# A change to a kernel

A Trainium2 kernel in raw Bass. Each change is traced through the code before it is run; then its result is given, and at the end why.

## The inputs

From the reference program:

~~~python
kernel_name = 'mk_macaron_d1_jaxref_r4_83dea8'
~~~

The reference program's inputs, by name, type and shape:

~~~text
L0_attn_x: float32 [4, 512, 512]
L0_attn_qkv_w: float32 [16, 48]
L0_attn_conv_w0: float32 [8, 1, 3, 3]
L0_attn_conv_b0: float32 [8]
L0_attn_conv_w1: float32 [8, 1, 3, 3]
L0_attn_conv_b1: float32 [8]
L0_attn_proj_w: float32 [16, 16]
L0_attn_proj_b: float32 [16]
L0_attn_ln_w: float32 [16]
L0_attn_ln_b: float32 [16]
L0_ffn_w12: float32 [8, 512, 512]
L0_ffn_w3: float32 [8, 512, 256]
L0_ffn_router_w: float32 [8, 512]
L0_ffn_expert_bias: float32 [8]
L0_ffn_sw1: float32 [2048, 512]
L0_ffn_sw2: float32 [2048, 512]
L0_ffn_sw3: float32 [512, 2048]
~~~

## The kernel

This version passes the check below. Parts that the changes do not touch are left out, as marked.

~~~python
from contextlib import ExitStack
import concourse.bass as bass
from concourse import mybir
ALU = mybir.AluOpType
ACT = mybir.ActivationFunctionType
AX = mybir.AxisListType
F32 = mybir.dt.float32
BF16 = mybir.dt.bfloat16
I32 = mybir.dt.int32
P = 128
EPS = 1e-5
class Count:
    def __init__(self, sem):
        self.sem = sem
# ... lines 15 to 28 left out
def macaron(nc, x, wall, rwT, ebias, qkvw, projw, projb, convw, convb, lnw, lnb, out):
    ROWS, D = x.shape
    NDC = D // P
    E = rwT.shape[1]
    NU = (wall.shape[0] - 1) // 2
    WW = wall.shape[2]
    HC = 256
    KT = HC // P
    NT = ROWS // P
    IMG = 512
    TI = IMG // P
    IMAGES = ROWS // IMG
    NB = (2 * ROWS + E * (P - 1)) // P
    C = qkvw.shape[0]
    H = C // 2
    WL = 8
    NTOK = WL * WL
    PL = NTOK * H
    HALVES = 2 * IMAGES
# ... lines 48 to 52 left out
    UNIT = NU * KT
    UNITS = 2 * IMAGES
    SLOTS_ALL = UNITS * UNIT
    ROUTED_AT = (UNIT + 7, 7 * UNIT + 4)
    assert W3OFF + KT * D == WW and NB == 39 and UNIT == 16 and NU == E and NT == 16
# ... lines 58 to 68 left out
    with ctx:
# ... lines 70 to 110 left out
        conv_tmp = sb("conv_tmp", [P, WL * (WL - 1) * H])
# ... lines 112 to 116 left out
        def S(name):
            if name not in sems:
                sems[name] = Count(ctx.enter_context(nc.semaphore(name)))
            return sems[name]
# ... lines 121 to 130 left out
        def words(at, n, dt=F32):
            a = region[:, at:at + n]
            return a if dt == F32 else a.bitcast(dt)
        def T(q):
            return rows[:, q, :]
# ... lines 136 to 145 left out
        logit3 = T(8)[:, D // 2:D // 2 + 8 * 3 * E].rearrange("p (t e) -> p t e", t=8)
# ... lines 147 to 157 left out
        def chunk(s):
            return order_of(s // UNIT)[s % UNIT // KT]
# ... lines 160 to 163 left out
        for ex in range(E):
            at = 2 * ex + 3 if ex < E - 1 else UNIT + 4
# ... lines 166 to 177 left out
        def raw_wait(e, kind, n):
            if n >= NU:
                e.wait_ge(S(f"expert_loaded{n - NU}").sem, 16)
            elif kind != "down":
# ... lines 182 to 225 left out
        def load_gu(e, s):
            u, m = s // UNIT, s % UNIT // KT + 2
            w = order_of(u)[m]
            if u == 1:
                e.wait_ge(S(f"split_stored{w % 2}").sem, 16 * NU // 2)
            e.wait_ge(S("h_u").sem, s + 1)
            e.dma_start(wb[:, w % 2, :, 0:GU], wsplit[w, :, :, 0:GU]).then_inc(S(f"gu_loaded{w % 2}").sem, 16)
        def load_down(e, s):
            u, m = s // UNIT, s % UNIT // KT + 2
            w = order_of(u)[m]
            e.wait_ge(S("h_d").sem, 4 * (s + 1))
            e.dma_start(wb[:, w % 2, :, GU:WW], wsplit[w, :, :, GU:WW]).then_inc(S(f"down_loaded{w % 2}").sem, 16)
        def reload_after(s):
            return s >= UNIT and s % 2 == 1 and s % UNIT < UNIT - 2 * KT
        def tile_slot(n):
            return TILE_SLOT[n]
        def row_of(n):
            t = n % NT
            return slice(t * P, (t + 1) * P)
        def crossed(e, n):
            e.wait_ge(S(f"p_xt{n % 4}").sem, 16 * (n // 4 + 1))
        def kept(e, n):
            e.wait_ge(S(f"p_kept{n % 4}").sem, 16 * (n // 4 + 1))
        class Prep:
            def __init__(self, n):
                self.n, self.f, self.i, self.tt = n, n // NT, n % NT // TI, n % TI
                self.j = n - NT
# ... lines 253 to 258 stand in the diff
                self.xr = T(base + self.q) if self.f else T((0, 1, 2, 3, 6, 7)[n % 6])
# ... lines 260 to 266 stand in the diff
                last = self.n - (4 if self.j >= 4 or self.n < 6 else 2)
                if self.low_rows and self.j < 4:
                    evacuated(e, 3)
                elif last >= 0:
                    e.wait_ge(S("p_third").sem, last + 1)
                    kept(e, last)
                    crossed(e, last)
            def sp_load(self, e):
                n = self.n
                if not self.f:
                    if n >= 6:
                        e.wait_ge(S("side_made").sem, piece("third", n - 6))
                    e.dma_start(self.xr, x[row_of(n), :]).then_inc(S(f"x_loaded{n % 6}").sem, 16)
                    return
                if self.tt == 0:
                    e.wait_ge(S("t_stored").sem, HALF_MOVES * (2 * self.i + 2))
                if self.low_rows:
                    evacuated(e, 3 + self.i)
                self.parts_free(e)
                e.dma_start(self.xr, x1d[row_of(n), :]).then_inc(S(f"p_rows{self.tt}").sem, 16)
                if self.j >= 4:
                    e.wait_ge(S("side_made").sem, piece("third", n - 4))
                e.dma_start(self.xc, attd[row_of(n), :]).then_inc(S(f"p_rows{self.tt}").sem, 16)
            def sp_store(self, e):
# ... lines 291 to 293 left out
            def sp_cross(self, e):
# ... lines 295 to 300 left out
                if self.f and self.tt == 0 and self.i < IMAGES - 1:
                    e.wait_ge(S("h_u").sem, UNIT * (self.i + 2 + 1))
# ... lines 303 to 338 left out
                if self.f:
                    e.wait_ge(S(f"p_x2st{self.tt}").sem, 16 * (self.j // 4 + 1))
                e.activation(self.parts[:, 0:D], self.xc, ACT.Copy).then_inc(S("p_hi").sem, 1)
            def vec_low(self, e):
                e.wait_ge(S("p_hi").sem, self.n + 1)
                e.tensor_tensor(self.parts[:, D:2 * D], self.xc, self.parts[:, 0:D], ALU.subtract).then_inc(S("p_lo").sem, 1)
            def vec_rest(self, e):
                e.wait_ge(S("p_hi").sem, self.n + 1)
                if self.low_by_vec:
                    e.wait_ge(S("p_lo").sem, self.n + 1)
                e.tensor_tensor(self.xc, self.xc, self.parts[:, 0:D], ALU.subtract).then_inc(S("p_rest").sem, 1)
            def act_low(self, e):
                e.wait_ge(S("p_rest").sem, self.n + 1)
                e.activation(self.parts[:, D:2 * D], self.xc, ACT.Copy).then_inc(S("p_lo").sem, 1)
            def vec_third(self, e):
                e.wait_ge(S("p_rest").sem, self.n + 1)
                e.wait_ge(S("p_lo").sem, self.n + 1)
                e.tensor_tensor(self.third, self.xc, self.parts[:, D:2 * D], ALU.subtract).then_inc(S("p_third").sem, 1)
            def pe_third(self, e, ps):
                if self.n == 0:
                    e.wait_ge(S("identb_ready").sem, 1)
                e.wait_ge(S("p_third").sem, self.n + 1)
                for c in range(NDC):
                    cols = slice(c * P, (c + 1) * P)
# ... lines 363 to 369 stand in the diff
                if self.n == 0:
                    e.wait_ge(S("router_parts").sem, 1)
                crossed(e, self.n)
                e.wait_ge(S("side_read").sem, piece("third", self.n))
                for c in range(NDC):
                    for k, part in enumerate((self.to[:, 0, c, self.cols], self.to[:, 1, c, self.cols], self.xT3[:, c * P:(c + 1) * P])):
                        m = e.matmul(ps[:, 0:3 * E], part, rw3[:, c].rearrange("p k e -> p (k e)"),
                                     start=(c == 0 and k == 0), stop=(c == NDC - 1 and k == 2))
                m.then_inc(S("side_made").sem, 1)
            def act_logits(self, e, ps):
                if self.n >= 8:
                    e.wait_ge(S("p_logit").sem, self.n // 4 - 1)
                e.activation(logit3[:, self.n % 8, :], ps[:, 0:3 * E], ACT.Copy).then_inc(S("side_read").sem, 1)
        def vec_logits(e, g):
            e.wait_ge(S("side_read").sem, piece("logits", 4 * g + 3))
            four = slice(4 * (g % 2), 4 * (g % 2) + 4)
            at = 4 * g % NT
            e.tensor_reduce(scores[:, at:at + 4, :], logit3[:, four, :].rearrange("p t (k e) -> p t e k", k=3), AX.X,
                            ALU.add).then_inc(S("p_logit").sem, 1)
        def vec_router(e):
            e.wait_ge(S("router_loaded").sem, 16)
            for k in range(3):
                if k:
                    e.wait_ge(S("router_part").sem, 2 * k - 1)
                    e.tensor_tensor(rw[:], rw[:], rw3[:, :, k - 1, :], ALU.subtract).then_inc(S("router_part").sem, 1)
                    e.wait_ge(S("router_part").sem, 2 * k)
                e.tensor_copy(rw3[:, :, k, :], rw[:]).then_inc(S("router_part" if k < 2 else "router_parts").sem, 1)
        def row_stats(e, o, row, q, name):
            o.sync()
            o.do(e.bn_stats(stats[:, q, :], row))
            o.sync()
            o.do(e.bn_aggr(mv[:, q, :], stats[:, q, :]))
            o.sync()
            e.tensor_scalar(mv[:, q, 1:2], mv[:, q, 1:2], EPS, None, ALU.add).then_inc(S(name).sem, 1)
        def pool_root(e, q, var, root, n):
            e.wait_ge(S(var).sem, n + 1)
            e.tensor_tensor(rstd[:, q, :], mv[:, q, 1:2], nhalf[:], ALU.pow).then_inc(S(root).sem, 1)
        EVACS = [(UNIT, 0, x, x1p, False), (ROUTED_AT[0], 1, x, x1p, False), (2 * UNIT, 1, x1p, x1d, True),
                 (3 * UNIT, 2, x1p, x1d, True), (4 * UNIT, 3, x1p, x1d, True), (5 * UNIT, 0, x2d, x2p, False),
                 (6 * UNIT, 1, x2d, x2p, False), (7 * UNIT, 2, x2d, x2p, False), (ROUTED_AT[1], 3, x2d, x2p, False),
                 (8 * UNIT, 3, None, out, False)]
        EV_AT = [ev[0] for ev in EVACS]
        EV_STORED = [16 * (v + 1 + sum(ev[4] for ev in EVACS[:v + 1])) for v in range(len(EVACS))]
        EV_LOAD = [at - 5 for at in EV_AT]
        EV_LOAD[0], EV_LOAD[1], EV_LOAD[2], EV_LOAD[5], EV_LOAD[6], EV_LOAD[8] = (
            UNIT - 2, EV_AT[1] - 4, EV_AT[2] - 2, EV_AT[5] - 4, EV_AT[6] - 3, EV_AT[8] - 3)
        LAST = len(EVACS) - 1
        class Evac:
            def __init__(self, v):
                self.v = v
                self.end, self.i, self.src, self.dst, self.ln = EVACS[v]
                self.k = sum(ev[4] for ev in EVACS[:v])
            def tile(self, tt):
                return T((5, 8, 2, 6)[tt] if self.v == LAST else tt)
            def rows(self, tt):
                return slice(self.i * IMG + tt * P, self.i * IMG + (tt + 1) * P)
            def sp_load(self, e):
                v = self.v
                if v == 0:
                    e.wait_ge(S("side_made").sem, piece("third", NT - 1))
                elif v in (2, 3):
                    combined(e, NT // 2 * (v - 1))
                else:
                    evacuated(e, v - 1)
                if 4 <= v < 8:
                    for n in range(NT + 4 * (v - 4) + 2, NT + 4 * (v - 3)):
                        kept(e, n)
                        crossed(e, n)
                        e.wait_ge(S("side_made").sem, piece("third", n))
                for tt in range(TI):
                    e.dma_start(T(tt), self.src[self.rows(tt), :]).then_inc(S(f"ev_x{tt}").sem, 16)
            def vec_sum(self, e, o):
                v = self.v
                for tt in range(TI):
                    t = self.tile(tt)
                    if v == LAST:
                        e.wait_ge(S("c_sum").sem, 2 * NT - TI + tt + 1)
# ... lines 447 to 451 left out
                if self.ln:
                    for tt in range(TI):
                        e.wait_ge(S("ev").sem, 4 * v + tt + 1)
                        row_stats(e, o, T(tt), 4 + tt, "ev_var")
            def pool_rstd(self, e):
                for tt in range(TI):
                    pool_root(e, 4 + tt, "ev_var", "ev_rstd", 4 * self.k + tt)
            def vec_norm(self, e):
                for tt in range(TI):
                    e.wait_ge(S("ev_rstd").sem, 4 * self.k + tt + 1)
                    e.wait_ge(S(f"ev_stored{tt}").sem, EV_STORED[self.v] - 16)
                    e.tensor_scalar(T(tt), T(tt), mv[:, 4 + tt, 0:1], rstd[:, 4 + tt, :], ALU.subtract,
                                    ALU.mult).then_inc(S("ev_ln").sem, 1)
            def sp_store(self, e):
                for tt in range(TI):
                    e.wait_ge(S("ev").sem, 4 * self.v + tt + 1)
                    e.dma_start(self.dst[self.rows(tt), :], self.tile(tt)).then_inc(S(f"ev_stored{tt}").sem, 16)
            def sp_store_ln(self, e):
                for tt in range(TI):
                    e.wait_ge(S("ev_ln").sem, 4 * self.k + tt + 1)
                    e.dma_start(xln2[self.rows(tt), :], T(tt)).then_inc(S(f"ev_stored{tt}").sem, 16)
        def evacuated(e, v):
            for tt in range(TI):
                e.wait_ge(S(f"ev_stored{tt}").sem, EV_STORED[v])
        WAYS = 3
        KEPT = 2 * NT - TI
        def combine_stores(m):
            return 2 if m < TI else 1 if m < KEPT else 0
        def stored_value(m):
            return 16 * sum(combine_stores(k) for k in range(m % WAYS, m + 1, WAYS))
# ... lines 482 to 484 left out
        class Combine:
            def __init__(self, m):
                self.m, self.f, self.q = m, m // NT, m % WAYS
                self.t = m % NT
                self.i = self.t // TI
                self.ln = m < TI
                self.a, self.b, self.r = (T(3 * self.q + k) for k in range(3))
                if m == 2 * NT - 1:
                    self.r = T(6)
# ... lines 494 to 498 left out
            def free(self, e):
# ... lines 500 to 502 left out
                elif self.m == 2 * NT - 1:
# ... lines 504 to 551 left out
        CHOSEN, WEIGHTS, PLACED = 19, 6, 41
        def advance(routing, n):
            for _ in range(n):
                next(routing)
        def pe_ranks(e, f, ps):
# ... lines 557 to 559 left out
            e.matmul(ps[:, P:P + NT * E], ones[:], msum, start=True, stop=True,
                     skip_group_check=True).then_inc(S("side_made").sem, 1)
        def act_ranks(e, f, ps):
            e.activation(ranked, ps[:, 0:2 * P], ACT.Copy).then_inc(S("side_read").sem, 1)
        def vec_list(e, o, f, k):
# ... lines 565 to 567 left out
            e.wait_ge(S("side_made").sem, piece("list", f, 0) if k else piece("ranks", f))
# ... lines 569 to 580 left out
        def pe_list(e, f, k, ps):
# ... lines 582 to 584 left out
            m.then_inc(S("side_made").sem, 1)
        def vec_idx(e, o, f):
            e.wait_ge(S("side_read").sem, piece("list", f, 1))
# ... lines 588 to 592 left out
        def route(e, o, f):
            at = 0
            small = []
            for shape in ((NT, E),) * 6 + ((NT + 1, E),) + ((NT, 1),) * 6 + ((E, 1),) * 2 + ((NB, E), (NB, 1)):
# ... lines 597 to 599 left out
                small.append(a.rearrange("p (a b) -> p a b", a=shape[0]) if shape[1] > 1 else a)
# ... lines 601 to 658 left out
            e.wait_ge(S("side_read").sem, piece("ranks", f))
# ... lines 660 to 699 left out
        def bias_product(e, ps):
            e.wait_ge(c_in.sem, CONSTS)
            e.matmul(ps[0:1, 0:64], cbcol[0:64, :], projf[0:64, :], start=True, stop=True).then_inc(S("side_made").sem, 1)
# ... lines 703 to 708 left out
        def attention_constants(e, o):
# ... lines 710 to 721 left out
            e.wait_ge(S("side_read").sem, piece("bias", 0))
# ... lines 723 to 726 left out
            o.do(e.tensor_tensor(wproj[:, :, 1, :], wproj[:, :, 0, :], lw[:][:, None, :].to_broadcast(full), ALU.mult))
            b4 = brow.rearrange("p (g t s c) -> p g t s c", g=4, t=4, s=2)
            yield from centre(b4[0:1, 0, :, 0, :], pbf[0:1, :].rearrange("p (t c) -> p t c", t=4), 1, mean4[0:1, :])
            o.do(e.tensor_tensor(b4[0:1, 0, :, 1, :], b4[0:1, 0, :, 0, :],
                                 lw[0:1, :][:, None, :].to_broadcast([1, 4, C]), ALU.mult))
            o.sync()
            yield
            for g in range(1, 4):
                o.do(e.tensor_copy(brow[0:1, g * P:(g + 1) * P], brow[0:1, 0:P]))
            o.sync()
            yield
            src = brow
            for q in range(3):
                o.do(e.tensor_copy(bpart[q][0:1, :], src[0:1, :]))
                o.sync()
                yield
                if q < 2:
                    o.do(e.tensor_tensor(brest[0:1, :], src[0:1, :], bpart[q][0:1, :], ALU.subtract))
                    o.sync()
                    yield
                    src = brest
            e.engine_nop().then_inc(S("bias_parts").sem, 1)
            yield
        HALF_MOVES = 16 * 8
# ... lines 751 to 757 stand in the diff
        NORM_SLOT = [b + 2 for b in B_SLOT[:-1]] + [B_SLOT[-1] + 2]
        OUT_AT = [((n + 2, 0), (n + 2, 1)) for n in NORM_SLOT[:-1]] + [((NORM_SLOT[-1] + 1, 4), (NORM_SLOT[-1] + 1, 5))]
# ... lines 760 to 783 stand in the diff
        SUM_SLOT = [TILE[4 * g + 3][LOGITS][0] + 1 for g in range(2 * IMAGES)]
        LIST_SLOT = [s + 4 for s in ROUTE_SLOT]
# ... lines 786 to 792 stand in the diff
            d, b, end = D_SLOT[h], B_SLOT[h], h == HALVES - 1
            PIECES += [(d - 2, m, "turn", h, m) for m in range(2)]
            PIECES += [((d - 2, 2), (d - 2, 5), (d - 1, 2), (d - 1, 5))[k] + ("qkv", h, k) for k in range(PAIRS)]
            PIECES += [(b, 4 + m, "back", h, m) for m in range(2)]
            PIECES += [(b + 1, 1 + 2 * k, "proj", h, k) for k in range(2)]
            PIECES += [OUT_AT[h][m] + ("out", h, m) for m in range(2)]
        PIECES.sort(key=lambda p: p[:2])
        PIECE_NO = {p[2:]: k for k, p in enumerate(PIECES)}
        def pieces_at(s, pos):
            return [(k, p[2:]) for k, p in enumerate(PIECES) if p[:2] == (s, pos)]
        def piece(kind, n, m=0):
            return PIECE_NO[kind, n, m] + 1
        def both(k):
            return k >= 0 and PIECES[k][2] in ("qkv", "proj")
        def pieces_before(s):
            return sum(p[0] < s for p in PIECES)
        WORKS = [("scores", 0, x) for x in range(4)] + [("max", 0, 0)] + [("scores", 1, x) for x in range(4)] + [
            ("max", 1, 0), ("sums", 0, 0)] + [("values", 0, x) for x in range(4)] + [("sums", 1, 0)] + [
            ("values", 1, x) for x in range(4)] + [("merge", 0, 0)]
        SHARE = {"scores": (1.3, 3.5), "values": (1.4, 3.6), "max": (1.5,), "sums": (0.7, 1.3), "merge": (2.8,)}
        PE_SHARE = {"third": 0.3, "logits": 0.5, "turn": 0.7, "qkv": 0.7, "back": 0.7, "proj": 1.2, "out": 0.7}
        def share(w):
            kind, r, x = w
# ... lines 816 to 822 stand in the diff
        COMBINE_SLOT = [ROUTED_AT[0] + 1 + 2 * (m // 3) + m % 3 // 2 for m in range(8)]
        COMBINE_SLOT += [2 * UNIT + 3 + m for m in range(8)]
        COMBINE_SLOT += [ROUTED_AT[1] + 2 * (m // 3) + m % 3 // 2 for m in range(NT)]
        WORK_SLOT = []
        for h, (d, b) in enumerate(zip(D_SLOT, B_SLOT)):
            left = [spare(h, s) for s in range(d, b)]
            rate = sum(left) / sum(share(w) for w in WORKS)
            at, room, done = d, left[0], 0.0
            WORK_SLOT.append({})
            for w in WORKS:
                cost = share(w) * rate
                while done + cost / 2 > room and at < b - 1:
                    at += 1
                    room += left[at - d]
                done += cost
                WORK_SLOT[-1][w] = at
        EXP_SLOT = [[at["max", r, 0] + 1 for r in range(2)] for at in WORK_SLOT]
        CONV_SLOT = EXP_SLOT
        def works_at(h, s):
            return [w for w in WORKS if WORK_SLOT[h][w] == s]
        class Half:
            def __init__(self, h):
                self.h, self.b = h, h // 2
                q = h % 2
# ... lines 847 to 863 left out
            def sp_load(self, e):
# ... lines 865 to 867 left out
                else:
                    e.wait_ge(S("side_made").sem, piece("out", h - 2, 1))
# ... lines 870 to 876 left out
            def sp_reload(self, e):
                e.wait_ge(S("side_made").sem, piece("qkv", min(self.h + 1, HALVES - 1), PAIRS - 1))
# ... lines 879 to 881 left out
            def sp_store(self, e):
                e.wait_ge(S("side_read").sem, piece("out", self.h, 1))
# ... lines 884 to 886 left out
            def pe_turn(self, e, m, ps):
# ... lines 888 to 892 left out
                mm.then_inc(S("side_made").sem, 1)
            def act_turn(self, e, m, ps):
                if m == 0:
                    if self.h >= 2:
                        e.wait_ge(S("t_out").sem, self.h - 1)
                    elif self.h == 0:
                        e.wait_ge(S("x3_kept").sem, 16)
                e.activation(self.tok[:, m * 512:(m + 1) * 512], ps[:], ACT.Copy).then_inc(S("side_read").sem, 1)
            def pe_qkv(self, e, k, ps):
                e.wait_ge(S("side_read").sem, piece("turn", self.h, k // 2))
# ... lines 903 to 908 left out
                mm.then_inc(S("side_made").sem, 1)
# ... lines 910 to 936 left out
            def vec_work(self, e, o, kind, r, k):
                h = self.h
                two = slice(k * 2 * P // 2, (k + 1) * 2 * P // 2)
                if kind == "scores":
                    if r == 0 and k == 0:
                        e.wait_ge(S("side_read").sem, piece("qkv", h, PAIRS - 1))
# ... lines 943 to 948 left out
                elif kind == "max":
# ... lines 950 to 955 left out
                elif kind == "sums":
# ... lines 957 to 961 left out
                elif kind == "values":
# ... lines 963 to 966 left out
                else:
# ... lines 968 to 972 left out
                    e.wait_ge(S("t_cv").sem, 2 * h + 2)
# ... lines 974 to 983 left out
            def pool_conv(self, e, o, r):
# ... lines 985 to 988 left out
                t = conv_tmp[:].rearrange("p (w b c) -> p w b c", w=WL, b=n)
# ... lines 990 to 993 left out
                for tap, a, b in ((0, slice(1, WL), slice(0, n)), (2, slice(0, n), slice(1, WL))):
# ... lines 995 to 1000 left out
                    else:
                        ins.then_inc(S("t_cv").sem, 1)
            def pe_back(self, e, m, ps):
# ... lines 1004 to 1008 left out
                mm.then_inc(S("side_made").sem, 1)
            def act_back(self, e, m, ps):
                e.activation(self.back[:, m * 512:(m + 1) * 512], ps[:], ACT.Copy).then_inc(S("side_read").sem, 1)
            def pe_proj(self, e, k, ps):
                if self.h == 0 and k == 0:
                    e.wait_ge(S("bias_moved").sem, 96)
                e.wait_ge(S("side_read").sem, piece("back", self.h, k))
# ... lines 1016 to 1024 left out
                mm.then_inc(S("side_made").sem, 1)
# ... lines 1026 to 1038 left out
            def vec_spread(self, e, o):
                e.wait_ge(S("side_read").sem, piece("proj", self.h, 1))
# ... lines 1041 to 1057 left out
            def pe_out(self, e, m, ps):
# ... lines 1059 to 1063 left out
                mm.then_inc(S("side_made").sem, 1)
# ... lines 1065 to 1067 left out
        def preps(s, stage):
            return [Prep(n) for n in range(2 * NT) if TILE[n][stage] == s]
        def combines(s):
            return [Combine(m) for m in range(2 * NT) if COMBINE_SLOT[m] == s]
        def evac_after(s):
            return [Evac(v) for v, at in enumerate(EV_AT) if at == s and s not in ROUTED_AT]
        def evac_ln_at(s):
            return [Evac(v) for v, at in enumerate(EV_AT) if at + 1 == s and EVACS[v][4]]
        at = [R_QKV]
# ... lines 1077 to 1090 left out
        with nc.Block() as blk:
            @blk.sync
            def _(e):
                for n in range(4):
                    Prep(n).sp_load(e)
                def load(dst, src):
                    e.dma_start(dst, src).then_inc(c_in.sem, 16)
                def const_load(k):
# ... lines 1099 to 1103 left out
                    elif 1 <= k <= 8:
                        t = k - 1
                        part = slice(C * t, C * t + C)
                        j = t % 4
                        w6 = wqkv[part, :].rearrange("p (a n) -> p a n", a=6)
                        q6 = qkvw.rearrange("p (a c) -> p a c", a=6)
                        e.dma_start(w6[:, 0, j:4 * H:4], q6[:, 0, :], allow_slow_non_contiguous=True).then_inc(c_in.sem, 16)
                        load(w6[:, 1:6, H * j:H * j + H], q6[:, 1:6, :])
                        load(projf[part, C * j:C * j + C], projw)
                    elif k == 9:
                        load(pbf[0:1, :], projb[:, 0:64])
                        load(cbcol, convb)
                def slot(s):
                    for p in preps(s, LOADED):
                        p.sp_load(e)
                    for v in range(LAST):
                        if s == EV_LOAD[v]:
                            Evac(v).sp_load(e)
                    for ev in evac_after(s):
                        ev.sp_store(e)
                    for ev in evac_ln_at(s):
                        ev.sp_store_ln(e)
                    for c in combines(s):
                        c.sp_store(e)
                    for c in combines(s + 1):
                        if c.m % NT >= WAYS:
# ... lines 1130 to 1136 stand in the diff
                        for n in range(4, 6):
                            Prep(n).sp_load(e)
                        for n in range(4):
                            Prep(n).sp_keep(e)
                        load_raw(e, NU)
                    if s == UNIT:
                        for n in range(NT - 4, NT):
                            crossed(e, n)
                        e.wait_ge(S("h_u").sem, UNIT)
                        e.dma_start(xT[0][:], wide(0)).then_inc(S("x_moved").sem, 16)
                        e.dma_start(xT3d, wide(WIDE)).then_inc(S("x3_kept").sem, 16)
                    if s == 2 * UNIT + 1:
                        e.wait_ge(S("x3_kept").sem, 16)
                        e.wait_ge(S("h_u").sem, 2 * UNIT)
                        e.dma_start(xT[1][:], xT3d).then_inc(S("x_moved").sem, 16)
                    if 0 <= s < UNIT and s % 2 == 0:
                        store_split(e, s // 2)
                    for n in raws_at(s):
                        load_raw(e, n)
                    if s >= CONST_SLOT:
                        for k in (2 * (s - CONST_SLOT) - 1, 2 * (s - CONST_SLOT)):
                            const_load(k)
                    if s == BIAS_SLOT + len(BIAS_STEPS):
                        bias_move(e)
                    for h in range(HALVES):
# ... lines 1162 to 1196 left out
            def _(e):
                expert = {}
                e.wait_ge(S("ident_ready").sem, 1)
                def products(ps, s, gu, name, between):
                    w, k, xt = chunk(s), s % 2, XT_READ[s // UNIT]
# ... lines 1202 to 1211 left out
                def down(s, tt):
                    w, k = chunk(s), s % 2
                    first, last = s == 0 or s in EV_AT, s + 1 in EV_AT
                    if first and s:
                        e.wait_ge(S("ev").sem, 4 * EV_AT.index(s) + tt + 1)
                    if s in ROUTED_AT and tt >= 2:
                        e.wait_ge(S("r_yo").sem, NB * (ROUTED_AT.index(s) + 1))
                    for i, (wp, hp) in enumerate(PASSES):
                        at = W3OFF + k * D
                        m = e.matmul(psD[tt][:], hs[:, s % 2, hp, tt * P:(tt + 1) * P], wb[:, w % 2, wp, at:at + D],
                                     start=(first and i == 0), stop=(last and i == 2))
                    m.then_inc(S("h_d").sem, 1)
                def down_ready(s):
                    e.wait_ge(S("h_lo").sem, s + 1)
                    if s % 2 == 0:
                        if s < UNIT:
                            e.wait_ge(S("w_low").sem, split_done("down", chunk(s)))
                        elif s % UNIT >= 2 * KT:
                            q, v = chunk_loaded(s // UNIT, s % UNIT // KT)
                            e.wait_ge(S(f"down_loaded{q}").sem, v)
                def sides(s, pos):
                    for k, (kind, n, m) in pieces_at(s, pos):
# ... lines 1234 to 1236 left out
                        elif k >= 2:
                            e.wait_ge(S("side_read").sem, k - 1)
                        if kind == "third":
                            Prep(n).pe_third(e, ps)
                        elif kind == "logits":
                            Prep(n).pe_logits(e, ps)
                        elif kind == "ranks":
                            pe_ranks(e, n, ps)
                        elif kind == "list":
                            pe_list(e, n, m, ps)
                        elif kind == "bias":
                            bias_product(e, ps)
                        elif kind == "turn":
                            Half(n).pe_turn(e, m, ps)
                        elif kind == "qkv":
                            Half(n).pe_qkv(e, m, ps)
                        elif kind == "back":
                            Half(n).pe_back(e, m, ps)
                        elif kind == "proj":
# ... lines 1256 to 1258 left out
                def slot(s):
                    u = s // UNIT
# ... lines 1261 to 1264 left out
                    if s % UNIT == 0:
# ... lines 1266 to 1269 left out
                    if s % 2 == 0:
                        if s < UNIT:
                            e.wait_ge(S("w_low").sem, split_done("gu" if s else "g", chunk(s)))
                        elif s % UNIT >= 2 * KT:
                            q, v = chunk_loaded(u, s % UNIT // KT)
# ... lines 1275 to 1277 left out
                    elif s:
# ... lines 1279 to 1299 left out
                def flush(s):
                    down_ready(s)
                    for tt in range(TI):
# ... lines 1303 to 1365 left out
            def _(e):
# ... lines 1367 to 1369 left out
                def sides(s, pos):
                    for k, (kind, n, m) in pieces_at(s, pos):
                        ps = side if both(k) else psS[k % 2]
                        e.wait_ge(S("side_made").sem, k + 1)
                        if kind == "third":
                            Prep(n).act_third(e, ps)
                        elif kind == "logits":
                            Prep(n).act_logits(e, ps)
                        elif kind == "ranks":
                            act_ranks(e, n, ps)
                        elif kind == "list":
                            e.activation(lists[:, m, :], ps[:, 0:2 * NB], ACT.Copy).then_inc(S("side_read").sem, 1)
                        elif kind == "bias":
                            e.activation(bprod[0:1, :], ps[0:1, 0:64], ACT.Copy).then_inc(S("side_read").sem, 1)
                        elif kind == "turn":
                            Half(n).act_turn(e, m, ps)
                        elif kind == "qkv":
                            Half(n).act_qkv(e, m, ps)
                        elif kind == "back":
                            Half(n).act_back(e, m, ps)
                        elif kind == "proj":
                            Half(n).act_proj(e, m, ps)
                        else:
                            Half(n).act_out(e, m, ps)
                def slot(s):
                    sides(s, 0)
                    if s >= 0:
                        if s >= 2:
                            e.wait_ge(S("h_lo").sem, s - 1)
                        e.wait_ge(S("h_g").sem, s + 1)
# ... lines 1400 to 1405 stand in the diff
                    if s >= 0:
                        e.wait_ge(S("h_mul").sem, s + 1)
                        if s >= 2:
                            e.wait_ge(S("h_d").sem, 4 * (s - 1))
                        e.activation(hs[:, s % 2, 0, :], sgh[:, s % 2, :], ACT.Copy).then_inc(S("h_hi").sem, 1)
                        if reload_after(s):
                            load_gu(e, s)
                    for p in preps(s, NORMED):
                        if p.by_act:
                            p.act_norm(e)
                    for p in preps(s, HIGH):
# ... lines 1417 to 1424 stand in the diff
                    sides(s, 4)
                    for h in range(HALVES):
                        if s == NORM_SLOT[h]:
                            Half(h).act_root(e)
                        for r in range(2):
                            if s == EXP_SLOT[h][r]:
                                Half(h).act_exp(e, r)
                    sides(s, 5)
                    for f in range(2):
                        if s == SIGMOID_SLOT[f]:
                            e.wait_ge(S("p_logit").sem, 4 * (f + 1))
                            e.activation(scores[:], scores[:], ACT.Sigmoid).then_inc(S("p_sc").sem, 1)
                def routed(f):
                    def hidden(k):
                        e.wait_ge(S("r_h").sem, NB * f + k + 1)
                        if k >= 2:
                            e.wait_ge(S("r_mul").sem, NB * f + k - 1)
                        e.activation(sg[k % 2], psH[k % 2][:, 0:HC], ACT.Silu).then_inc(S("r_silu").sem, 1)
                        e.wait_ge(S("r_mul").sem, NB * f + k + 1)
                        if k >= 2:
                            e.wait_ge(S("r_HT").sem, NB * f + k - 1)
                        e.activation(hb[k % 2][:, 0, :], hf[k % 2], ACT.Copy).then_inc(S("r_hbh").sem, 1)
                    def result(k):
# ... lines 1448 to 1461 left out
            def _(e):
# ... lines 1463 to 1497 left out
                def slot(s):
# ... lines 1499 to 1506 left out
                    for p in preps(s, STATS):
# ... lines 1508 to 1519 left out
                    for h in range(HALVES):
# ... lines 1521 to 1525 left out
                for s in range(START, SLOTS_ALL):
                    if s in ROUTED_AT:
                        f = ROUTED_AT.index(s)
                        for k in range(RX, NB):
                            gather_rows(f, k)
                        for m in range(WAYS):
                            Combine(NT * f + m).pool_gather(e)
                    slot(s)
            @blk.vector
            def _(e):
                o = Own(e, own["dve"])
                e.wait_ge(S("ident_ready").sem, 1)
                routing = [None, None]
                def slot(s):
                    if s >= 0:
                        e.wait_ge(S("h_silu").sem, s + 1)
                        e.wait_ge(S("h_u").sem, s + 1)
                        e.tensor_tensor(sgh[:, s % 2, :], psU[:], sgh[:, s % 2, :], ALU.mult).then_inc(S("h_mul").sem, 1)
                    if s in ROUTED_AT:
                        e.wait_ge(S("h_hi").sem, s + 1)
                        e.tensor_tensor(hs[:, s % 2, 1, :], sgh[:, s % 2, :], hs[:, s % 2, 0, :],
                                        ALU.subtract).then_inc(S("h_lo").sem, 1)
                    for ev in evac_after(s):
                        ev.vec_sum(e, o)
# ... lines 1550 to 1555 stand in the diff
                    for ev in evac_ln_at(s):
                        ev.vec_norm(e)
                    for p in preps(s, STATS):
                        p.vec_stats(e, o)
                    for p in preps(s, NORMED):
                        if TILE[p.n][STATS] == s:
                            p.vec_norm(e)
                    for c in combines(s):
                        c.vec_sum(e, o)
                    for c in combines(s):
                        if c.ln:
                            c.vec_norm(e)
                    for p in preps(s - 1, HIGH):
                        if p.n < 4:
                            p.vec_low(e)
                    if s == 0:
                        vec_router(e)
                    if s >= 0:
# ... lines 1574 to 1592 stand in the diff
                    for f in range(2):
                        k = s - ROUTE_SLOT[f]
                        if k == 0:
                            if f == 0:
# ... lines 1597 to 1603 stand in the diff
                            vec_idx(e, o, f)
                    if s == BIAS_SLOT:
                        routing.append(attention_constants(e, o))
                    if BIAS_SLOT <= s < BIAS_SLOT + len(BIAS_STEPS):
                        advance(routing[2], BIAS_STEPS[s - BIAS_SLOT])
                    for h in range(HALVES):
                        if s == NORM_SLOT[h]:
                            Half(h).vec_spread(e, o)
                    for h in range(HALVES):
                        for kind, r, k in works_at(h, s):
                            Half(h).vec_work(e, o, kind, r, k)
# ... lines 1615 to 1620 stand in the diff
                        e.wait_ge(S("r_silu").sem, NB * f + k + 1)
                        if k >= 2:
                            e.wait_ge(S("r_hbl").sem, NB * f + k - 1)
                        e.tensor_tensor(hf[k % 2], psH[k % 2][:, HC:2 * HC], sg[k % 2], ALU.mult).then_inc(
                            S("r_mul").sem, 1)
                        e.wait_ge(S("r_hbh").sem, NB * f + k + 1)
                        e.tensor_tensor(hb[k % 2][:, 1, :], hf[k % 2], hb[k % 2][:, 0, :],
                                        ALU.subtract).then_inc(S("r_hbl").sem, 1)
                    def hidden_T(k):
                        e.wait_ge(S("r_HT").sem, NB * f + k + 1)
                        if k >= 2:
                            e.wait_ge(S("r_y").sem, NB * f + k - 1)
                        e.tensor_copy(hT[k % 2].rearrange("p a k n -> p (a k n)"), psHT).then_inc(S("r_hT").sem, 1)
                    for k in range(NB):
                        if k:
                            hidden_T(k - 1)
                        hidden(k)
                    hidden_T(NB - 1)
                for s in range(START, SLOTS_ALL):
                    if s in ROUTED_AT:
                        routed(ROUTED_AT.index(s))
                    slot(s)
                Evac(LAST).vec_sum(e, o)
def kernel(L0_attn_x, L0_attn_qkv_w, L0_attn_conv_w0, L0_attn_conv_b0, L0_attn_conv_w1, L0_attn_conv_b1, L0_attn_proj_w,
# ... lines 1645 to 1650 left out
    B, R, D = L0_attn_x.shape
    E = L0_ffn_w12.shape[0]
    NU = L0_ffn_sw1.shape[0] // 256
# ... lines 1654 to 1662 left out
    arrays = {
        "x": A(L0_attn_x).reshape(B * R, D),
        "wall": np.concatenate([np.stack([wsh, wrt], 1).reshape(2 * NU, P, -1), wsh[:1]], 0),
        "rwT": A(L0_ffn_router_w).T,
# ... lines 1667 to 1670 left out
        "convw": np.concatenate([A(L0_attn_conv_w0)[:, 0, 1, :].T, A(L0_attn_conv_w1)[:, 0, :, 1].T], 1),
# ... lines 1672 to 1682 left out
~~~

## The check

Each version is built for the chip and then run in the instruction-level simulator with its race detector on. The run must end, and the outputs must be finite and agree with the reference within bounds. A version can fail by a data race, a semaphore race, a deadlock, NaN or inf, wrong values, a read of memory that it has not written, or a refusal by the build. The simulator fills memory that was never written with NaN and refuses most reads of bytes that still belong to an earlier tile.

## Change 1, to the kernel above

~~~diff
--- before.py
+++ after.py
@@ -253,6 +253,7 @@
                 self.q = n % 2
                 self.v = (0, 1, 8, 9)[n % 4]
                 self.by_act = n < 4 or NT <= n < 2 * NT - TI
+                self.late = NT <= n < 2 * NT - TI
                 self.low_by_vec = n < 4 or n >= 2 * NT - TI
                 self.low_rows = self.f and self.tt >= 2
                 base = 0 if self.low_rows else 4
@@ -260,7 +261,7 @@
                 self.xc = T(base + 2 + self.q) if self.f else self.xr
                 self.parts = words((n - 2) * D, D, BF16) if n in (2, 3) else T(base + self.q).bitcast(BF16)
                 self.third = self.xc[:, 0:D // 2].bitcast(BF16)
-                self.xT3 = T(8).bitcast(BF16)[:, 0:D]
+                self.xT3 = (conv_tmp[:, 0:D // 2] if n >= 2 * NT - TI and n % 2 else T(8)[:, 0:D // 2]).bitcast(BF16)
                 self.to = XT[IMAGES * self.f + self.i]
                 self.cols = slice(self.tt * P, (self.tt + 1) * P)
             def parts_free(self, e):
@@ -363,7 +364,10 @@
                     m = e.transpose(ps.bitcast(BF16)[:, cols], self.third[:, cols], identb[:])
                 m.then_inc(S("side_made").sem, 1)
             def act_third(self, e, ps):
-                if self.n:
+                if self.n > 2 * NT - TI:
+                    e.wait_ge(S("t_cv").sem, 2 * HALVES)
+                    e.wait_ge(S("side_made").sem, piece("logits", self.n - 2))
+                elif self.n:
                     e.wait_ge(S("side_made").sem, piece("logits", self.n - 1))
                 e.activation(self.xT3, ps.bitcast(BF16)[:, 0:D], ACT.Copy).then_inc(S("side_read").sem, 1)
             def pe_logits(self, e, ps):
@@ -751,7 +755,7 @@
         PAIRS = WL // 2
         BIAS_SLOT, BIAS_STEPS = UNIT - 4, (4, 4, 4, 3)
         CONST_SLOT = 1
-        LOADED, STATS, NORMED, HIGH, THIRD, TURNED, LOGITS = range(7)
+        LOADED, STATS, NORMED, HIGH, LOW, TURNED, LOGITS = range(7)
         D_SLOT = [ROUTED_AT[0] + 6 + 35 * h // 4 for h in range(HALVES)]
         LOAD_SLOT = [ROUTED_AT[0] + 1, ROUTED_AT[0] + 5] + [d - 4 for d in D_SLOT[2:]]
         B_SLOT = D_SLOT[1:] + [D_SLOT[-1] + 8]
@@ -760,24 +764,24 @@
         TILE = []
         for n in range(NT):
             at = n - 7 if n < 4 else n - 4
-            third, turned, logits_at = at + 2, (at + 3, 2), (at + 3, 5)
+            low, turned, logits_at = at + 2, (at + 3, 2), (at + 3, 5)
             if n < 4:
                 at = n - 7
-                third = (0, 0, 1, 1)[n]
+                low = at + 1
                 turned = ((1, 3), (2, 0), (2, 4), (3, 1))[n]
                 logits_at = ((1, 5), (2, 2), (2, 5), (3, 2))[n]
             elif n == 4:
                 turned, logits_at = (3, 3), (3, 5)
-            TILE.append((n - 5 if n >= 6 else None, at, at + 1, at + 1 if n < 4 else at + 2, third, turned, logits_at))
+            TILE.append((n - 5 if n >= 6 else None, at, at + 1, at + 1 if n < 4 else at + 2, low, turned, logits_at))
         for i in range(IMAGES):
             ready = OUT_AT[2 * i + 1][1][0] + 1
             if i < IMAGES - 1:
                 for at in (ready + 1, ready + 2, ready + 3, ready + 4):
-                    TILE.append((at - 1, at, at + 1, at + 2, at + 2, (at + 3, 2), (at + 3, 5)))
+                    TILE.append((at - 1, at, at + 1, at + 2, at + 3, (at + 4, 2), (at + 4, 5)))
             else:
                 for at in (ready + 1, ready + 2):
-                    TILE.append((at - 1, at, at, at + 1, at + 1, (at + 2, 1), (at + 2, 3)))
-                    TILE.append((at - 1, at, at, at + 1, at + 1, (at + 2, 4), (at + 2, 5)))
+                    TILE.append((at - 1, at, at, at + 1, at + 1, (at + 2, 2), (at + 2, 4)))
+                    TILE.append((at - 1, at, at, at + 1, at + 1, (at + 2, 3), (at + 2, 5)))
         START = TILE[0][STATS]
         SIGMOID_SLOT = [TILE[NT * f + NT - 1][LOGITS][0] for f in range(2)]
         ROUTE_SLOT = SIGMOID_SLOT
@@ -786,7 +790,7 @@
         assert all(LIST_SLOT[f] + 3 < ROUTED_AT[f] for f in range(2))
         PIECES = [t[TURNED] + ("third", n, 0) for n, t in enumerate(TILE)]
         PIECES += [t[LOGITS] + ("logits", n, 0) for n, t in enumerate(TILE)]
-        PIECES += [(ROUTE_SLOT[f] + 2 - f, 0 if f == 0 else 3, "ranks", f, 0) for f in range(2)]
+        PIECES += [(ROUTE_SLOT[f] + 2, 0, "ranks", f, 0) for f in range(2)]
         PIECES += [(LIST_SLOT[f] + 1 + k, 4, "list", f, k) for f in range(2) for k in range(2)]
         PIECES += [(BIAS_SLOT - 1, 5, "bias", 0, 0)]
         for h in range(HALVES):
@@ -816,7 +820,7 @@
             return SHARE[kind][(x if kind in ("scores", "values") else r) % len(SHARE[kind])]
         def spare(h, s):
             left = 7.5 - 0.8 + sum(PE_SHARE.get(p[2], 1.0) for p in PIECES if p[0] == s)
-            left -= sum(2.2 * (t[STATS] == s) + 0.6 * (t[NORMED] == s) + 1.4 * (t[HIGH] == s) for t in TILE)
+            left -= sum(2.2 * (t[STATS] == s) + 0.6 * (t[NORMED] == s) + 0.7 * (t[HIGH] == s) + 0.7 * (t[LOW] == s) for t in TILE)
             left -= 7.0 * (s in NORM_SLOT) + 2.8 * (s in EV_AT)
             left -= sum((1.5 + 2.0 * (m < TI)) * (at == s) for m, at in enumerate(COMBINE_SLOT))
             return max(left, 0.5)
@@ -1130,7 +1134,7 @@
                             c.sp_load(e)
                     for p in preps(s, NORMED):
                         p.sp_store(e)
-                    for p in preps(s, HIGH):
+                    for p in preps(s, LOW):
                         p.sp_cross(e)
                     if s == -1:
                         load_raw(e, 1)
@@ -1400,6 +1404,9 @@
                         e.activation(sgh[:, s % 2, :], psG[:], ACT.Silu).then_inc(S("h_silu").sem, 1)
                         if s >= 2 and reload_after(s - 2):
                             load_down(e, s - 2)
+                    for p in preps(s, LOW):
+                        if p.late:
+                            p.act_low(e)
                     sides(s, 1)
                     sides(s, 2)
                     sides(s, 3)
@@ -1417,8 +1424,8 @@
                         p.act_high(e)
                     for kind, n in splits_at(s)[:1]:
                         act_split(e, kind, n)
-                    for p in preps(s, HIGH):
-                        if not p.low_by_vec:
+                    for p in preps(s, LOW):
+                        if not p.low_by_vec and not p.late:
                             p.act_low(e)
                     for kind, n in splits_at(s)[1:]:
                         act_split(e, kind, n)
@@ -1550,6 +1557,9 @@
                     for g in range(2 * IMAGES):
                         if s == SUM_SLOT[g] and g % 4 < 3:
                             vec_logits(e, g)
+                    for p in preps(s, LOW):
+                        if p.late:
+                            p.vec_third(e)
                     for p in preps(s, NORMED):
                         if TILE[p.n][STATS] < s:
                             p.vec_norm(e)
@@ -1574,19 +1584,20 @@
                         for p in preps(s, HIGH):
                             if p.low_by_vec:
                                 p.vec_low(e)
-                        for p in preps(s, HIGH):
-                            p.vec_rest(e)
+                        for p in preps(s, LOW):
+                            if not p.late:
+                                p.vec_rest(e)
                     for kind, n in splits_at(s)[:1]:
                         vec_split(e, kind, n)
                     if s >= 0:
-                        for p in preps(s, HIGH):
-                            p.vec_third(e)
+                        for p in preps(s, LOW):
+                            if not p.late:
+                                p.vec_third(e)
                     for kind, n in splits_at(s)[1:]:
                         vec_split(e, kind, n)
-                    for p in preps(s, THIRD):
-                        if p.n < 4:
-                            p.vec_rest(e)
-                            p.vec_third(e)
+                    for n in (0, 1) if s == 0 else (2, 3) if s == 1 else ():
+                        Prep(n).vec_rest(e)
+                        Prep(n).vec_third(e)
                     for f in range(2):
                         if s == ROUTE_SLOT[f]:
                             vec_logits(e, 4 * f + 3)
@@ -1597,7 +1608,8 @@
                                 e.wait_ge(c_in.sem, CONSTS)
                             routing[f] = route(e, o, f)
                         if 0 <= k <= 3:
-                            advance(routing[f], (CHOSEN, WEIGHTS, PLACED // 2, PLACED - PLACED // 2)[k])
+                            first = 8 if f else CHOSEN
+                            advance(routing[f], (first, CHOSEN + WEIGHTS - first, PLACED // 2, PLACED - PLACED // 2)[k])
                         if 0 <= s - LIST_SLOT[f] <= 1:
                             vec_list(e, o, f, s - LIST_SLOT[f])
                         if s == LIST_SLOT[f] + 3:
@@ -1615,6 +1627,9 @@
                     for h in range(HALVES):
                         if s == NORM_SLOT[h]:
                             Half(h).vec_finish(e, o)
+                    for p in preps(s, HIGH):
+                        if p.late:
+                            p.vec_rest(e)
                 def routed(f):
                     Evac(8 if f else 1).vec_sum(e, o)
                     def hidden(k):
~~~

### Trace

1. The diff, in order.
   - `self.late` is new, true for n = 16..27.
   - `xT3` for n = 29 and 31 moves to `conv_tmp[:, 0:D // 2]`; otherwise it stays the first half of T(8).
   - `act_third` gets new waits on `t_cv` and `side_made` for n > 28.
   - Stage THIRD becomes LOW.
   - The TILE table changes: late tiles get LOW = at+3, TURNED (at+4,2), LOGITS (at+4,5). The last four get new positions.
   - Ranks for f = 1 move to (ROUTE+2, 0).
   - `spare` splits its weight between HIGH and LOW.
   - SP issues `sp_cross` at LOW instead of HIGH.
   - ACT gets an early `act_low` for late tiles. The later one filters on LOW.
   - Vector gets an early `vec_third` for late tiles, LOW in the ordinary rest/third, explicit n = 0..3, a split `advance`, and `vec_rest` for late tiles at the end of the slot.

2. Constants. NT = 16, TI = 4 and UNIT = 16, so ROWS = 2048, IMAGES = 4, HALVES = 8, ROUTED_AT = (23, 116).
   - D_SLOT = 29 + 35h//4 = 29, 37, 46, 55, 64, 72, 81, 90.
   - B_SLOT = 37, 46, 55, 64, 72, 81, 90, 98. NORM_SLOT = 39, 48, 57, 66, 74, 83, 92, 100.
   - OUT_AT slots for h = 1, 3, 5, 7 are 50, 68, 85, 101, so `ready` = 51, 69, 86, 102.

3. `xT3` and `conv_tmp`. Could n = 29 write over Pool's conv scratch?
   - `vec_work` merge waits `t_cv` >= 2h+2, so each half gives two increments and the total is 16 = 2*HALVES. ACT for 29 waits for 16.
   - n = 30 reuses T(8) and waits for logits 28. n = 31 reuses `conv_tmp` and waits for logits 29. n = 28 waits for logits 27.
   - `conv_tmp` is 56·H words wide and float data is bitcast to BF16; D//2 is 256 at most if D fills one bank in `psD`, and the exact H is derived from `C // 2`.
   - Pieces run third a, third b, logits a, logits b at positions 2, 3, 4, 5, the same order on PE and ACT. This pair of buffers holds.

4. Early tiles. n = 0..3: HIGH = at+1 and LOW = at+1, so the cross slot is unchanged. LOW is negative there, so the `s >= 0` blocks skip them and the explicit (0,1) and (2,3) match the old third slots 0,0,1,1. n = 4..15: LOW = at+2 = HIGH, unchanged. Closed.

5. Late tile n = 16 (at = 52): HIGH 54, LOW 55, TURNED 56.
   - ACT `act_high` in slot 54 increments `p_hi`. Vector `vec_rest` at the end of slot 54 waits for `p_hi` and increments `p_rest` to 17.
   - ACT `act_low` early in slot 55 waits `p_rest` >= 17 and increments `p_lo`. Vector `vec_third` waits for both.
   - Is `xc` overwritten while being read? `vec_rest` waits for `p_hi`, and `vec_third` waits for `p_lo`, so no. The counts go up in n order on each queue.

6. Routing, f = 1. ROUTE_SLOT = LOGITS slot of n = 31 = 106. Vector advances 8 in slot 106 and 17 in slot 107, 25 = 19 + 6 in all. Ranks run at (108, 0), after CHOSEN is issued, as for f = 0. LIST_SLOT = 110 and 110+3 = 113 < 116, so the assert passes.

7. The moved `sp_cross`. Who waits for a crossing on the SP queue? `Evac.sp_load` for 4 <= v < 8 waits on `kept`, `crossed` and third for n in `range(NT + 4 * (v - 4) + 2, NT + 4 * (v - 3))`. In SP's `slot(s)`, `Evac(v).sp_load(e)` at `s == EV_LOAD[v]` comes before `for p in preps(s, LOW): p.sp_cross(e)`. So LOW of the named tiles must be strictly below EV_LOAD[v].
   - EV_AT = 16, 23, 32, 48, 64, 80, 96, 112, 116, 128. EV_LOAD[4] = 59, EV_LOAD[5] = 80-4 = 76, EV_LOAD[6] = 96-3 = 93, EV_LOAD[7] = 107.

8. v = 4: tiles 18 and 19. n = 19 has at = 55, LOW = 58, TURNED (59, 2). The cross is issued in slot 58, before SP's slot 59. SP then waits for PE's third 19 at (59, 2), which needs Vector's `vec_third` in slot 58. No printed line makes that depend on a later SP command. This one passes.

9. v = 5: tiles 22 and 23. Image 1 has at = 70..73, so n = 23 has at = 73: LOADED 72, STATS 73, NORMED 74, HIGH 75, LOW 76, TURNED (77, 2).
   - SP in slot 76 reaches `Evac(5).sp_load(e)` first. `crossed(e, 23)` waits `p_xt3` >= 16·(23//4+1) = 96.
   - The tiles of that semaphore up to n = 23 are 3, 7, 11, 15, 19, 23, one 16 each by `crossed`'s own formula. Before n = 23 the value is 80.
   - The crossing of n = 23 is issued by `sp_cross` in `preps(76, LOW)`, further down the same SP slot. Under the old table it went with HIGH = 75, one slot before the wait.

10. Could another engine raise `p_xt3`? The body of `sp_cross` is partly left out, but the only printed caller is the SP loop over LOW, and the wait's arithmetic needs one increment per tile. The wait stands on SP's in-order stream in front of the command that satisfies it. The Trainium skill's DMA page says that a semaphore wait for a DMA happens on the issuing sequencer before dispatch, so SP cannot go past it.

11. Does anything release it? No printed clear or other increment exists. PE slot 77 has third 23 ready, but SP never reaches the crossing, so `pe_logits` for n = 23, which calls `crossed`, also stops. Evac 5's rows never load. v = 6 repeats the pattern: n = 27 has at = 90, LOW = 93 = EV_LOAD[6]. For v = 7, tiles 30 and 31 have LOW = 105 < 107, so that one is ordered.

12. Weighing. The buffer swap for n >= 28, the early tiles, the late split and the routing steps hold on the printed lines. The SP self-wait in slot 76 is met on every schedule and precedes the last-image changes. No race was found before it. The forecast is that the run stops there, with SP waiting for its own later DMA.

Verdict before the run: it deadlocks (chance of passing: 3 in 100).

### Result

The version deadlocked.

~~~text
DeadlockException: Deadlock detected!
simulate(): machine quiescent with 17 timeline(s) still parked — deadlock:
  core 0 I-18243: parked on SemWait { wait: SyncWait { sync_type: semaphore, id: 126, ant_name: Some("side_made"), wait_mode: sem_ge_imm, wait_value: Some(118), wait_reg: None }, receive_overhead_ns: 4 }
  core 0 I-19923: parked on SemWait { wait: SyncWait { sync_type: semaphore, id: 209, ant_name: Some("h_hi"), wait_mode: sem_ge_imm, wait_value: Some(79), wait_reg: None }, receive_overhead_ns: 35 }
  core 0 I-22303: parked on SemWait { wait: SyncWait { sync_type: semaphore, id: 185, ant_name: Some("h_silu"), wait_mode: sem_ge_imm, wait_value: Some(79), wait_reg: None }, receive_overhead_ns: 11 }
[cut]
~~~

## Trying a fix

Steps 9 and 10 found it. The wait for `side_made` at 118 is ACT's for logits 23, the 118th piece, which PE withholds in slot 77 behind `crossed`; `h_silu` and `h_hi` at 79 belong to slot 78. The print is cut. Loads 5 and 6 need slots 77 and 94.

~~~diff
--- before.py
+++ after.py
@@ -417,5 +417,5 @@
         EV_LOAD = [at - 5 for at in EV_AT]
         EV_LOAD[0], EV_LOAD[1], EV_LOAD[2], EV_LOAD[5], EV_LOAD[6], EV_LOAD[8] = (
-            UNIT - 2, EV_AT[1] - 4, EV_AT[2] - 2, EV_AT[5] - 4, EV_AT[6] - 3, EV_AT[8] - 3)
+            UNIT - 2, EV_AT[1] - 4, EV_AT[2] - 2, EV_AT[5] - 3, EV_AT[6] - 2, EV_AT[8] - 3)
         LAST = len(EVACS) - 1
         class Evac:
~~~

SP now issues crossings 23 and 27 in slots 76 and 93, before the loads that wait for them in 77 and 94. The third pieces they also await stand in those slots on PE and need only earlier SP commands, as already for v = 4. The rows still load before the sums of slots 80 and 96. The remaining risks are left-out SP commands now behind the waits, and a race in the last image that the deadlock hid. Chance of passing: 82 in 100.

The patched version passed the check.

The pass confirms that the run ends and the outputs agree; the patched version was not run on a chip. The patch cures the fault and keeps the whole change, giving up one slot of lead for loads 5 and 6. No run tested the 6 alone. "The third pieces they also await stand in those slots on PE" holds for 23 and 27; thirds 22 and 26 stand one slot earlier, at 76 and 93.

## Why change 1 failed

The rule that decides the case is that a wait can never be met when it stands, on the same in-order queue, ahead of an increment without which the semaphore cannot reach the awaited count. It comes from the code, with the DMA page of the Trainium skill placing semaphore waits on the issuing sequencer, so a chip would hang too. Before the change, the crossings of n = 23 and n = 27 went out with HIGH, in slots 75 and 92, one slot ahead of the loads that wait for them.

The trace in hindsight. The forecast of a deadlock was right, and by the real cause. Steps 7, 9 and 10 decided it, and they hold. Step 11 foresaw that `pe_logits` for n = 23 stops, which the parked wait on `side_made` bears out by count. Its second stop, v = 6 in slot 93, was never reached by a run; the patched version moves that load to slot 94. Step 10 rested partly on the left-out body of `sp_cross`, and the result fits its assumption of one increment per tile. The patched version carries the same `conv_tmp`, early-tile and routing edits, so the check has no complaint about them; the chip is not settled by that.

To carry over. When a command that raises a semaphore is moved to a later pipeline slot, list each wait for it on the same issuing queue and compare slot numbers, and on a tie the order inside the slot.
